# A change to a kernel

A Trainium2 kernel in raw Bass. Each change is traced through the code before it is run; then its result is given, and at the end why.

## The inputs

From the reference program:

~~~python
kernel_name = 'mk_gnn_resnorm_d2_gnn_r32_baa2d3'
~~~

The reference program's inputs, by name, type and shape:

~~~text
x: float32 [3125, 128]
src: int32 [100000]
dst: int32 [100000]
edge_attr_16: float32 [100000, 16]
edge_attr_16_n2: float32 [100000, 16]
L0_gnn_Wq: float32 [128, 64]
L0_gnn_Wang_k: float32 [128, 16]
L0_gnn_Wlin_k: float32 [128, 64]
L0_gnn_W1k: float32 [16, 64]
L0_gnn_b1k: float32 [64]
L0_gnn_W2k: float32 [64, 64]
L0_gnn_Wang_v: float32 [128, 16]
L0_gnn_Wlin_v: float32 [128, 128]
L0_gnn_W1v: float32 [16, 64]
L0_gnn_b1v: float32 [64]
L0_gnn_W2v: float32 [64, 128]
L0_gnn_Wdot: float32 [8, 8]
L0_gnn_Wout: float32 [128, 128]
L1_gnn_W1: float32 [3, 128, 128]
L1_gnn_b1: float32 [3, 128]
L1_gnn_W2: float32 [3, 128, 128]
L1_gnn_b2: float32 [3, 128]
L1_gnn_gamma: float32 [3, 128]
L1_gnn_beta: float32 [3, 128]
~~~

## The kernel

This version passes the check below. Parts that the changes do not touch are left out, as marked.

~~~python
from contextlib import ExitStack
import concourse.bass as bass
from concourse import mybir
F32 = mybir.dt.float32
F16 = mybir.dt.float16
I32 = mybir.dt.int32
BF16 = mybir.dt.bfloat16
ALU = mybir.AluOpType
ACT = mybir.ActivationFunctionType
AX_X = mybir.AxisListType.X
def gnn(nc, x, src, dst, edge_attr, edge_sh, Wq, Wang_k, Wlin_k, W1k, b1k, W2k, Wang_v, Wlin_v, W1v, b1v, W2v,
        Wdot, Wout, L_W1, L_b1, L_W2, L_b2, L_gamma, L_beta, out):
    N, D = x.shape
    E = src.shape[0]
    A = edge_attr.shape[1]
    HID = W1k.shape[1]
    DK = W2k.shape[1]
    HD = Wdot.shape[0]
    H = DK // HD
    DVH = D // H
    L = L_W1.shape[0]
    P = 125
    NB = N // P
    T = E // P
    G = 4
    GE = G * P
    IT = E // (2 * GE)
    CH = 10
    CE = E // CH
    CT = T // CH
    CG = (E // GE) // CH
    CHH = CH * H
    NC = E // GE
    SK = 4
    WA = 20
    NWA = -(-N // WA)
    RA = NC + NWA - 1
    SA = 2 * NC
    QA = SA // SK
    RB = NC + NB - 1
    SB = -(-RB // 16) * 16
    QB = SB // SK
    PW = NB * WA
    GW = 500 // WA
    BIG = -1.0e30
    W = D + H
    NG = [(g, min(4, NB - g)) for g in range(0, NB, 4)]
    assert N == NB * P and E == IT * 2 * GE and RA <= SA and QA <= 128 and E == CH * CE and GW * WA == 4 * P
    ctx = ExitStack()
    with ctx:
        def sb(name, shape, dt=F32):
            return ctx.enter_context(nc.sbuf_tensor(name, shape, dt))
        def sem(name):
            return ctx.enter_context(nc.semaphore(name))
        def dram(name, shape, dt=F32):
            return nc.dram_tensor(name, shape, dt, kind="Internal").ap()
# ... lines 57 to 59 left out
        DUMMY = 4
        adj = dram("adj", (NWA + DUMMY, P, PW), BF16)
        adj_res = dram("adj_res", (NWA + DUMMY, P, PW), BF16)
# ... lines 63 to 74 left out
        Wlk = sb("Wlk", [D, DK])
        Wlv = sb("Wlv", [D, D])
        W1c = sb("W1c", [2 * A, 2 * HID])
        W2kb = sb("W2kb", [2 * HID, DK])
        W2vb = sb("W2vb", [2 * HID, D])
        b1c = sb("b1c", [2 * HID, 1])
        Wang_pad = sb("Wang_pad", [D, 2, 2 * A])
        WangT = sb("WangT", [2 * A, 2, D])
# ... lines 83 to 96 left out
        goal = sb("goal", [1, SA], I32)
# ... lines 98 to 103 left out
        flag_i = sb("flag_i", [1, 2], I32)
        flag_col = sb("flag_col", [100, 1])
        x_nm = sb("x_nm", [P, NB, D])
        idx_src = sb("idx_src", [P, 2, G], I32)
        idx_dst = sb("idx_dst", [P, 2, G], I32)
        es = sb("es", [P, 2, G, 2, A])
        ring = sb("ring", [P, 16, D])
        xg = ring[:, 0:2 * G, :]
        qg = ring[:, 2 * G:3 * G, :].rearrange("p a (b d) -> p (a b) d", b=2)
        radk = sb("radk", [P, 2, G, DK])
        radv = sb("radv", [P, 2, G, D])
        kt = sb("kt", [P, 2, G, DK])
        vo = sb("vo", [P, 2, G, D])
        alpha_em = sb("alpha_em", [P, T * H])
        bufA = sb("bufA", [128, CE])
        bufR = sb("bufR", [128, CE])
# ... lines 120 to 122 left out
        rest = bufA[0:P, GW * PW // 2:GW * PW // 2 + 8 * D].rearrange("p (s e) -> p s e", s=2)
        parts = bufP[0:P, 0:NB * 3 * D].rearrange("p (b w f) -> p b w f", b=NB, w=3)
        yk, yv, hidT = (bufA[:, k * 2 * GE:(k + 1) * 2 * GE].rearrange("p (q e) -> p q e", q=2) for k in range(3))
        al = bufA[0:CHH, :]
        run = bufR[0:CHH, :]
        pen = bufP[0:CHH, 0:CE + 1]
        dst_s = sb("dst_s", [CHH, 1], I32)
# ... lines 130 to 137 left out
        cnt_bf = bufR[0:P, 3500:4000].bitcast(BF16).rearrange("p (s c) -> p s c", s=2)
        cnt_res = bufR[0:P, 4000:4500].bitcast(BF16).rearrange("p (s c) -> p s c", s=2)
# ... lines 140 to 146 left out
        ends = sb("ends", [CHH, 4])
# ... lines 148 to 156 left out
        bank = [ctx.enter_context(nc.psum_tensor(f"bank{i}", [128, 512], F32)) for i in range(8)]
        def rows(buf, n, k):
            return buf[0:n, k * SK * GE:(k + 1) * SK * GE].rearrange("s (k e) -> s k e", k=SK)
# ... lines 160 to 175 left out
        s_idx = [sem(f"s_idx{q}") for q in range(2)]
        s_es = [sem(f"s_es{q}") for q in range(2)]
        s_gx = [sem(f"s_gx{q}") for q in range(2)]
        s_gq = [sem(f"s_gq{q}") for q in range(2)]
        s_vst = [sem(f"s_vst{q}") for q in range(2)]
        s_T, s_gk, s_gv, s_hid, s_E = sem("s_T"), sem("s_gk"), sem("s_gv"), sem("s_hid"), sem("s_E")
        s_sTc, s_xTc, s_hidc, s_radc = sem("s_sTc"), sem("s_xTc"), sem("s_hidc"), sem("s_radc")
        s_y, s_v, s_t1, s_t2, s_al, s_vfree = (sem("s_y"), sem("s_v"), sem("s_t1"), sem("s_t2"), sem("s_al"),
                                               sem("s_vfree"))
        s_afree, s_st = sem("s_afree"), sem("s_st")
        s_pad, s_relaid = sem("s_pad"), sem("s_relaid")
        s_halo, s_dsts, s_alT, s_alc = sem("s_halo"), sem("s_dsts"), sem("s_alT"), sem("s_alc")
        s_endsd, s_endT, s_carT, s_rowE = sem("s_endsd"), sem("s_endT"), sem("s_carT"), sem("s_rowE")
        s_sub, s_exp, s_eT, s_eTc = sem("s_sub"), sem("s_exp"), sem("s_eT"), sem("s_eTc")
        s_vld = [sem(f"s_vld{u}") for u in range(4)]
        s_oh, s_sc, s_mm, s_acc, s_ready = sem("s_oh"), sem("s_sc"), sem("s_mm"), sem("s_acc"), sem("s_ready")
        s_deg0, s_deg, s_degT, s_flag, s_flagT = sem("s_deg0"), sem("s_deg"), sem("s_degT"), sem("s_flag"), sem("s_flagT")
        s_keepr, s_keepT, s_goal = sem("s_keepr"), sem("s_keepT"), sem("s_goal")
        s_ohA, s_bm, s_cnt, s_cbf, s_cres = sem("s_ohA"), sem("s_bm"), sem("s_cnt"), sem("s_cbf"), sem("s_cres")
        s_adst = [sem(f"s_adst{k}") for k in range(2)]
        s_arst = [sem(f"s_arst{k}") for k in range(2)]
# ... lines 197 to 203 left out
        s_out = sem("s_out")
        def done(g):
            return g + 3
        def one_ago(g):
            return g + 2
        def two_ago(g):
            return g + 1
        PASS_A = [s_T, s_hid, s_E, s_sTc, s_xTc, s_hidc, s_radc, s_y, s_al]
        NA = [(d * GW, min(GW, NWA - d * GW)) for d in range(-(-NWA // GW))]
        NGRP = len(NG)
        assert len(NA) == NGRP
        LG = [(l, d) for l in range(L) for d in range(NGRP)]
        block = ctx.enter_context(nc.Block())
        @block.sync
        def _(sp):
            with nc.allow_non_contiguous_dma(reason="one value for each chunk"):
                sp.dma_start(first_dst[:, :], dst.rearrange("(o c e) -> o c e", o=1, e=GE)[:, :, 0]).then_inc(s_fd, 16)
            sp.wait_ge(s_deg0, 1)
            sp.dma_start(deg0.bitcast(I32), dst.rearrange("(p e) -> p e", p=100)).then_inc(s_deg, 16)
            sp.dma_start(deg1.bitcast(I32)[0:99, :], dst[256:256 + 99000].rearrange("(p e) -> p e", p=99)).then_inc(s_deg, 16)
            sp.dma_start(deg1.bitcast(I32)[99:100, 0:E - 99256], dst[99256:E].rearrange("(p e) -> p e", p=1)).then_inc(s_deg, 16)
            sp.dma_start(x_nm[:, :, :], x.rearrange("(b p) f -> p b f", p=P)).then_inc(s_x, 16)
            sp.wait_ge(s_zero, 1)
            loads = [(Wq_sb[:, :], Wq), (Wlk[:, :], Wlin_k), (Wlv[:, :], Wlin_v),
                     (W1c[0:A, 0:HID], W1k), (W1c[0:A, HID:], W1v), (W2kb[0:HID, :], W2k), (W2vb[HID:, :], W2v),
                     (b1c[0:HID, :], b1k.rearrange("(a b) -> a b", b=1)),
                     (b1c[HID:, :], b1v.rearrange("(a b) -> a b", b=1)),
                     (Wang_pad[:, 0, A:], Wang_k), (Wang_pad[:, 1, A:], Wang_v)]
# ... lines 232 to 255 left out
            v_v = v_table.rearrange("(i q p j) f -> i q p (j f)", p=P, q=2, j=G)
            def one(view, i):
                return view[bass.ds(i, 1)] if not isinstance(i, int) else view[i:i + 1]
            def load(i, q):
                sp.dma_start(idx_src[:, q, :], one(src_v, i)[0, q]).then_inc(s_idx[q], 16)
                sp.dma_start(idx_dst[:, q, :], one(dst_v, i)[0, q]).then_inc(s_idx[q], 16)
                sp.dma_start(es[:, q, :, 0, :], one(ea_v, i)[0, q]).then_inc(s_es[q], 16)
                sp.dma_start(es[:, q, :, 1, :], one(sh_v, i)[0, q]).then_inc(s_es[q], 16)
            def store(i, q):
                sp.wait_ge(s_v, 2 * i + q + 1)
                sp.sem_inc(s_pad, 1)
                sp.dma_start(one(v_v, i)[0, q], vo[:, q, :, :].rearrange("p j f -> p (j f)")).then_inc(s_vst[q], 16)
            def stored(i):
                for q in range(2):
                    sp.wait_ge(s_vst[q], 16 * i + 16)
                    sp.sem_inc(s_vfree, 1)
            def put(n, k):
                w = sp.value_load(goal[0:1, bass.ds(n, 1)], min_val=0, max_val=NWA + DUMMY - 1)
                sp.wait_ge(s_cbf, n + 2)
                sp.sem_inc(s_pad, 1)
                sp.dma_start(adj[bass.ds(w, 1)][0], cnt_bf[:, k, :]).then_inc(s_adst[k], 16)
                with sp.If(over):
                    sp.wait_ge(s_cres, n + 1)
                    sp.sem_inc(s_pad, 1)
                    sp.dma_start(adj_res[bass.ds(w, 1)][0], cnt_res[:, k, :]).then_inc(s_arst[k], 16)
                sp.sem_inc(s_pad, 1)
            def put_done(i, k, m):
                sp.wait_ge(s_adst[k], 32 * i + 16 * m + 16)
                sp.sem_inc(s_pad, 1)
                with sp.If(over):
                    sp.wait_ge(s_arst[k], 32 * i + 16 * m + 16)
                    sp.sem_inc(s_pad, 1)
                sp.sem_inc(s_afree, 1)
            sp.wait_ge(s_goal, 1)
            sp.wait_ge(s_flag, 1)
            over = sp.value_load(flag_i[0:1, 0:1], min_val=0, max_val=1)
            sp.sem_inc(s_vfree, 2)
            sp.sem_inc(s_afree, 2)
            for q in range(2):
                load(0, q)
            with sp.Fori(0, IT - 1) as i:
                for q in range(2):
                    g = 2 * i + q
                    sp.wait_ge(s_gx[q], 16 * G * (i + 1))
                    sp.wait_ge(s_gq[q], 16 * G * (i + 1))
                    sp.sem_inc(s_pad, 1)
                    sp.wait_ge(s_T, done(g))
                    sp.sem_inc(s_pad, 1)
                    load(i + 1, q)
                    put(4 * i + 2 * q, 0)
                    put(4 * i + 2 * q + 1, 1)
                    store(i, q)
                    put_done(i, 0, q)
                    put_done(i, 1, q)
                stored(i)
            for q in range(2):
                put(4 * (IT - 1) + 2 * q, 0)
                put(4 * (IT - 1) + 2 * q + 1, 1)
                store(IT - 1, q)
                put_done(IT - 1, 0, q)
                put_done(IT - 1, 1, q)
            stored(IT - 1)
            sp.wait_ge(s_halo, 1)
            sp.wait_ge(s_al, 2 * IT + 2)
            dview = bufR[0:CHH, :].bitcast(I32)
            for c in range(CH):
                sp.dma_start(dview[c * H:(c + 1) * H, :], dst[c * CE:(c + 1) * CE].partition_broadcast(H)).then_inc(s_dsts, 16)
                if c < CH - 1:
                    sp.dma_start(dst_s[c * H:(c + 1) * H, :], dst[(c + 1) * CE:(c + 1) * CE + 1].partition_broadcast(H)).then_inc(s_dsts, 16)
            v_c = v_table.rearrange("(c p j) f -> c p (j f)", p=P, j=G)
            with sp.Fori(0, SB // 4) as i:
                for u in range(4):
                    c = sp.value_load(walkB[0:1, 0, bass.ds(4 * i + u, 1)], min_val=0, max_val=NC - 1)
                    sp.wait_ge(s_sc, 4 * i + u + 1)
                    sp.sem_inc(s_pad, 1)
                    sp.dma_start(ring[:, 4 * u:4 * u + 4, :].rearrange("p j f -> p (j f)"), v_c[bass.ds(c, 1)][0]).then_inc(s_vld[u], 16)
            def residue(n):
                w0, nw = NA[n % NGRP]
                with sp.If(over):
                    sp.wait_ge(s_main, n + 1)
                    sp.dma_start(adj_sb[n % 2][:, 0:nw, :], adj_res[w0:w0 + nw].rearrange("w p c -> p w c")).then_inc(s_ares, 16)
                sp.sem_inc(s_pad, 1)
            for n, (l, d) in enumerate(LG):
# ... lines 339 to 343 left out
                else:
                    sp.wait_ge(s_ready, 1)
                sp.dma_start(adj_sb[n % 2][:, 0:nw, :], adj[w0:w0 + nw].rearrange("w p c -> p w c")).then_inc(s_ald[n % 2], 16)
                if n >= 1:
                    residue(n - 1)
# ... lines 349 to 354 left out
        def _(pool):
            pool.memset(ident[:, :], 0.0).then_inc(s_ident0, 1)
            pool.wait_ge(s_ident0, 1)
            pool.affine_select(out=ident[:, :], in_=ident[:, :], compare_op=ALU.not_equal, fill=1.0, base=0,
                               pattern=[[-1, 128]], channel_multiplier=1).then_inc(s_ident, 1)
            pool.iota(iota_i[:, :], pattern=[[1, P]], base=0, channel_multiplier=0).then_inc(s_iota, 1)
            pool.iota(iota_pair_i[:, :], pattern=[[1, PW]], base=0, channel_multiplier=0).then_inc(s_iota, 1)
            for k, q in enumerate((QA, QB)):
                pool.iota(step_i[k][:, :], pattern=[[q, SK]], base=0, channel_multiplier=1).then_inc(s_iota, 1)
            pool.iota(chunk_i[:, :], pattern=[[1, NC]], base=0, channel_multiplier=0).then_inc(s_iota, 1)
            pool.iota(dummy_i[:, :], pattern=[[0, SA // DUMMY], [1, DUMMY]], base=NWA, channel_multiplier=0).then_inc(s_iota, 1)
            pool.wait_ge(s_steps, 1)
            for rws, table, ci in ((srcR, src, c_i[0]), (dstR, dst, c_i[0]), (dstRB, dst, c_i[1])):
                for k in range(SK):
                    pool.indirect_dma_start(rws[:, k, :].bitcast(I32), None, table.rearrange("(c e) -> c e", e=GE),
                                            bass.IndirectOffsetOnAxis(ap=ci[:, k:k + 1], axis=0)).then_inc(s_rows, 16)
            pool.wait_ge(s_qst, 16)
            with pool.Fori(0, IT) as i:
                for q in range(2):
                    g = 2 * i + q
                    pool.wait_ge(s_idx[q], 32 * i + 32)
                    pool.wait_ge(s_T, two_ago(g))
                    pool.wait_ge(s_al, two_ago(g))
                    pool.sem_inc(s_pad, 1)
                    for j in range(G):
                        pool.indirect_dma_start(xg[:, q * G + j, :], None, x,
                                                bass.IndirectOffsetOnAxis(ap=idx_src[:, q, j:j + 1], axis=0)).then_inc(s_gx[q], 16)
                    for j in range(G):
                        pool.indirect_dma_start(qg[:, q * G + j, :], None, q_table,
                                                bass.IndirectOffsetOnAxis(ap=idx_dst[:, q, j:j + 1], axis=0)).then_inc(s_gq[q], 16)
        @block.scalar
        def _(act):
            for s in (s_sTc, s_xTc, s_hidc, s_radc):
                act.sem_inc(s, 2)
            act.wait_ge(s_wangT, 1)
            act.copy(WangT[:, :, :], bank[7][0:2 * A, 0:2 * D].rearrange("p (w f) -> p w f", w=2)).then_inc(s_wang, 1)
            for k, (g, m) in enumerate(NG):
                act.wait_ge(s_xnT, k + 1)
                act.copy(fT[:, g * P:(g + m) * P], bank[k % 2][:, 0:m * P]).then_inc(s_xn, 1)
            for k, (g, m) in enumerate(NG):
                act.wait_ge(s_qT, k + 1)
                act.copy(h1T[0:DK, g * P:(g + m) * P], bank[2 + k % 2][0:DK, 0:m * P]).then_inc(s_qTc, 1)
            def copies(g, q):
                act.wait_ge(s_T, done(g))
                act.wait_ge(s_hid, two_ago(g))
                act.copy(sT[:, q, :], bank[1][0:2 * A, 0:GE]).then_inc(s_sTc, 1)
                act.wait_ge(s_y, two_ago(g))
                act.copy(xT[:, q, :], bank[0][:, 0:GE]).then_inc(s_xTc, 1)
            def relu(g, q):
                act.wait_ge(s_hid, done(g))
                act.wait_ge(s_E, two_ago(g))
                act.activation(hidT[:, q, :], bank[1][:, 0:GE], ACT.Relu, bias=b1c[:, 0:1]).then_inc(s_hidc, 1)
            def rads(g, q):
                act.wait_ge(s_E, done(g))
                act.wait_ge(s_al, two_ago(g))
                act.copy(radk[:, q, :, :], bank[5][0:P, 256:512].rearrange("p (j k) -> p j k", j=G))
                act.copy(radv[:, q, :, :], bank[7][0:P, :].rearrange("p (j k) -> p j k", j=G)).then_inc(s_radc, 1)
            def narrow(n, k):
                act.wait_ge(s_cnt, n + 2)
                act.wait_ge(s_afree, n + 1)
                act.copy(cnt_bf[:, k, :], cnt[:, k, :]).then_inc(s_cbf, 1)
            act.sem_inc(s_cbf, 1)
            with act.Fori(0, IT) as i:
                for q in range(2):
                    g = 2 * i + q
                    copies(g, q)
                    relu(g, q)
                    narrow(2 * g, 0)
                    rads(g, q)
                    narrow(2 * g + 1, 1)
            for k in range(0, CG):
                if k % 2 == 1:
                    act.wait_ge(s_alT, k + 1)
# ... lines 428 to 431 left out
            base = {"nf": 0}
            def features():
                for k, (g, m) in enumerate(NG):
                    act.wait_ge(s_nfT, base["nf"] + k + 1)
                    act.copy(fT[:, g * P:(g + m) * P], bank[k % 2][:, 0:m * P]).then_inc(s_nfc, 1)
                base["nf"] += len(NG)
            def root(n, sd, var, scale):
                act.wait_ge(s_var, n)
                act.activation(sd, var, ACT.Sqrt, bias=eps[0:sd.shape[0], 0:1], scale=scale).then_inc(s_sd, 1)
            features()
            root(1, st25[:, 2, :], st25[:, 1, :], 1.0 / D)
            for k, (g, m) in enumerate(NG):
                act.wait_ge(s_nfT, NGRP + k + 1)
                act.copy(fT[:, g * P:(g + m) * P], bank[k % 2][:, 0:m * P]).then_inc(s_nfc, 1)
            def split(n, g, m, of):
                act.copy(parts[:, g:g + m, 0, :], of).then_inc(s_hi, 1)
                act.wait_ge(s_r1, n + 1)
                act.copy(parts[:, g:g + m, 1, :], rest[:, n % 2, 0:m * D].rearrange("p (b f) -> p b f", b=m)).then_inc(s_mid, 1)
            for k, (g, m) in enumerate(NG):
                act.wait_ge(s_ready, 1)
# ... lines 452 to 467 left out
        def _(pe):
# ... lines 469 to 474 left out
            pe.matmul(bank[5][0:QA, 0:2 * NC], lhsT=ones[:, 0:QA], rhs=start_row[:, :, :].rearrange("o w c -> o (w c)"),
                      start=True, stop=True).then_inc(s_startB, 1)
            pe.wait_ge(s_degT, 1)
            pe.transpose(bank[6][0:1, 0:100], flag_col[:, :], ident[0:100, 0:100]).then_inc(s_flagT, 1)
# ... lines 479 to 489 left out
            for k, (g, m) in enumerate(NG):
# ... lines 491 to 493 left out
                pe.matmul(bank[2 + k % 2][0:DK, 0:m * P], lhsT=Wq_sb[:, :], rhs=fT[:, g * P:(g + m) * P],
                          start=True, stop=True).then_inc(s_qT, 1)
            pe.wait_ge(s_qTc, len(NG))
            for k, g in enumerate(range(0, NB, 8)):
# ... lines 498 to 515 left out
            pe.wait_ge(s_keepr, 1)
            pe.matmul(bank[6][0:P, 0:SA], lhsT=ones[:, 0:P], rhs=keep_row[:, :], start=True, stop=True).then_inc(s_keepT, 1)
            pe.wait_ge(s_goal, 1)
            def turn(i, q, g):
                pe.wait_ge(s_gx[q], 16 * G * i + 16 * G)
                pe.wait_ge(s_es[q], 32 * i + 32)
                pe.wait_ge(s_xTc, one_ago(g))
                pe.wait_ge(s_hidc, one_ago(g))
                for j in range(G):
                    pe.transpose(bank[1][0:2 * A, j * P:(j + 1) * P], es[:, q, j, :, :].rearrange("p w a -> p (w a)"),
                                 ident[0:P, 0:P])
                for j in range(G):
                    mm = pe.transpose(bank[0][:, j * P:(j + 1) * P], xg[:, q * G + j, :], ident[0:P, 0:P])
                mm.then_inc(s_T, 1)
            def features(q, g):
                pe.wait_ge(s_sTc, done(g))
                pe.wait_ge(s_y, one_ago(g))
                for w in range(2):
                    pe.matmul(bank[2 + w][:, 0:GE], lhsT=WangT[:, w, :], rhs=sT[:, q, :], start=True, stop=True)
                pe.wait_ge(s_hidc, one_ago(g))
                pe.matmul(bank[1][:, 0:GE], lhsT=W1c[:, :], rhs=sT[:, q, :], start=True, stop=True).then_inc(s_hid, 1)
            def edges(q, g):
                pe.wait_ge(s_y, done(g))
                pe.wait_ge(s_hidc, done(g))
                pe.wait_ge(s_al, one_ago(g))
                pe.wait_ge(s_radc, one_ago(g))
                for j in range(G):
                    e = slice(j * P, (j + 1) * P)
                    pe.matmul(bank[5][0:P, 256 + j * DK:256 + (j + 1) * DK], lhsT=hidT[:, q, e], rhs=W2kb[:, :], start=True, stop=True)
                    pe.matmul(bank[7][0:P, j * D:(j + 1) * D], lhsT=hidT[:, q, e], rhs=W2vb[:, :], start=True, stop=True)
                    pe.matmul(bank[5][0:P, j * DK:(j + 1) * DK], lhsT=yk[:, q, e], rhs=Wlk[:, :], start=True, stop=True)
                    mm = pe.matmul(bank[6][0:P, j * D:(j + 1) * D], lhsT=yv[:, q, e], rhs=Wlv[:, :], start=True, stop=True)
                mm.then_inc(s_E, 1)
            def count(n, k):
                pe.wait_ge(s_ohA, n + 1)
                pe.wait_ge(s_cnt, n + 1)
                for j in range(G):
                    mm = pe.matmul(bank[4][0:P, 0:PW], lhsT=ohl[:, k, j, :], rhs=ohp[:, k, j, :], start=(j == 0), stop=(j == G - 1))
                mm.then_inc(s_bm, 1)
            with pe.Fori(0, IT) as i:
                for q in range(2):
                    g = 2 * i + q
                    turn(i, q, g)
                    features(q, g)
                    count(2 * g, 0)
                    edges(q, g)
                    count(2 * g + 1, 1)
            pe.wait_ge(s_relaid, 1)
            for k in range(CG):
                if k >= 2:
# ... lines 566 to 593 left out
            def transposed(k0):
                pe.wait_ge(s_nm, k0)
                for k, (g, m) in enumerate(NG):
                    if k >= 2:
                        pe.wait_ge(s_nfc, base["nf"] + k - 1)
                    for b in range(m):
                        mm = pe.transpose(bank[k % 2][:, b * P:(b + 1) * P], tmp[:, (g + b) * D:(g + b + 1) * D], ident[0:P, 0:P])
                    mm.then_inc(s_nfT, 1)
                base["nf"] += len(NG)
                pe.wait_ge(s_nfc, base["nf"])
# ... lines 604 to 619 left out
            pe.wait_ge(s_nfc, 2 * NGRP)
            pe.wait_ge(s_flag, 1)
            over = pe.value_load(flag_i[0:1, 0:1], min_val=0, max_val=1)
            def products(n, first):
                d = n % NGRP
                o = bank[n % 2][:, 0:NA[d][1] * WA]
                cols = adj_sb[n % 2][:, 0:NA[d][1], :].rearrange("p w (b n) -> p b w n", b=NB)
                for b in range(NB):
                    for w in range(3):
                        mm = pe.matmul(o, lhsT=parts[:, b, w, :], rhs=cols[:, b], start=first and b == 0 and w == 0,
                                       stop=False)
                return mm
            def close(n):
                d = n % NGRP
                return pe.matmul(bank[n % 2][:, 0:NA[d][1] * WA], lhsT=zero_bf[0:P, :],
                                 rhs=adj_sb[n % 2][:, 0:NA[d][1], 0:WA], start=False, stop=True)
            def mlp1(l, k):
                g, m = NG[k]
                pe.wait_ge(s_hT, l * NGRP + k + 1)
                if k >= 2:
                    pe.wait_ge(s_m1c, l * NGRP + k - 1)
                pe.matmul(bank[2 + k % 2][:, 0:m * P], lhsT=LW1[:, l, :], rhs=fT[:, g * P:(g + m) * P], start=True, stop=True).then_inc(s_m1, 1)
            def mlp2(l, k):
                g, m = NG[k]
                pe.wait_ge(s_m1c, l * NGRP + k + 1)
                if k >= 2:
                    pe.wait_ge(s_m2c, l * NGRP + k - 1)
                pe.matmul(bank[4 + k % 2][:, 0:m * P], lhsT=LW2[:, l, :], rhs=h1T[:, g * P:(g + m) * P], start=True, stop=True).then_inc(s_m2, 1)
            for l in range(L):
                pe.wait_ge(s_parts, (l + 1) * NGRP)
                for d in range(NGRP):
                    n = l * NGRP + d
                    pe.wait_ge(s_ald[n % 2], 16 * (n // 2) + 16)
                    if n >= 2:
                        pe.wait_ge(s_hT, n - 1)
                    products(n, True).then_inc(s_main, 1)
                    with pe.If(over):
                        pe.wait_ge(s_ares, 16 * n + 16)
# ... lines 658 to 674 left out
        def _(dve):
            chain = [0]
            def link(ins):
                chain[0] += 1
                ins.then_inc(s_d, 1)
                dve.wait_ge(s_d, chain[0])
# ... lines 681 to 688 left out
            dve.memset(keep_row[:, :], 0.0)
            dve.memset(deg1, 0.0).then_inc(s_deg0, 1)
            dve.memset(W1c[:, :], 0.0)
            dve.memset(W2kb[:, :], 0.0)
            dve.memset(W2vb[:, :], 0.0)
            dve.memset(Wang_pad[:, :, :], 0.0)
            dve.memset(eps[:, :], 1e-5)
            dve.memset(ones[:, :], 1.0)
# ... lines 697 to 702 left out
            C = 12582912.0
            def window(o, of, size, k):
                link(dve.tensor_scalar(o, of, (size - 1) / 2.0, 1.0 / size, ALU.subtract, ALU.mult))
                link(dve.tensor_scalar(o, o, C, None, ALU.add))
                link(dve.tensor_scalar(o, o, C, None, ALU.subtract))
# ... lines 708 to 732 left out
            for k, g in enumerate(range(0, NB, 8)):
                m = min(8, NB - g)
                dve.wait_ge(s_qn, k + 1)
                dve.tensor_copy(qn[:, g * DK:(g + m) * DK], bank[4][0:P, 0:m * DK]).then_inc(s_qnc, 1)
            dve.wait_ge(s_rows, 16 * 3 * SK)
            for k in range(SK):
# ... lines 739 to 767 left out
            def gated(q, g):
                dve.wait_ge(s_xTc, done(g))
                dve.wait_ge(s_hid, done(g))
                dve.wait_ge(s_E, two_ago(g))
                dve.tensor_tensor(yk[:, q, :], xT[:, q, :], bank[2][:, 0:GE], ALU.mult)
                dve.tensor_tensor(yv[:, q, :], xT[:, q, :], bank[3][:, 0:GE], ALU.mult).then_inc(s_y, 1)
            def finish(i, q, g):
                dve.wait_ge(s_radc, done(g))
                dve.tensor_tensor(kt[:, q, :, :], radk[:, q, :, :],
                                  bank[5][0:P, 0:256].rearrange("p (j k) -> p j k", j=G), ALU.mult).then_inc(s_t1, 1)
                dve.wait_ge(s_vfree, g + 1)
                dve.tensor_tensor(vo[:, q, :, :], radv[:, q, :, :],
                                  bank[6][0:P, :].rearrange("p (j k) -> p j k", j=G), ALU.mult).then_inc(s_v, 1)
                dve.wait_ge(s_gq[q], 16 * G * i + 16 * G)
                dve.wait_ge(s_t1, g + 1)
                dve.tensor_tensor(kt[:, q, :, :], kt[:, q, :, :], qg[:, q * G:(q + 1) * G, :], ALU.mult).then_inc(s_t2, 1)
                dve.wait_ge(s_t2, g + 1)
                dve.reduce_sum(alpha_em[:, bass.ds(g * (G * H), G * H)],
                               kt[:, q, :, :].rearrange("p j (h k) -> p (j h) k", h=H), axis=AX_X).then_inc(s_al, 1)
            def mark(n, k):
                dve.wait_ge(s_bm, n + 1)
                for j in range(G):
                    dve.tensor_scalar(ohl[:, k, j, :], iota_p[0:P, :], loA[:, bass.ds(n, 1), j], None, ALU.is_equal)
                    m = dve.tensor_scalar(ohp[:, k, j, :], iota_pair[0:P, :], pairA[:, bass.ds(n, 1), j], None, ALU.is_equal)
                m.then_inc(s_ohA, 1)
            def take(n, k):
                dve.wait_ge(s_bm, n + 3)
                dve.wait_ge(s_cbf, n)
                dve.wait_ge(s_cnt, n + 1)
                dve.scalar_tensor_tensor(out=cnt[:, k, :], in0=cnt[:, 1 - k, :], scalar=keep[:, bass.ds(n, 1)],
                                         in1=bank[4][0:P, 0:PW], op0=ALU.mult, op1=ALU.add).then_inc(s_cnt, 1)
                with dve.If(over):
                    dve.wait_ge(s_cbf, n + 2)
                    dve.wait_ge(s_cnt, n + 2)
                    dve.tensor_tensor(cnt_res[:, k, :], cnt[:, k, :], cnt_bf[:, k, :], ALU.subtract).then_inc(s_cres, 1)
                dve.sem_inc(s_pad, 1)
            over = dve.value_load(flag_i[0:1, 0:1], min_val=0, max_val=1)
            link(dve.memset(cnt, 0.0))
            mark(0, 0)
            with dve.Fori(0, IT) as i:
                for q in range(2):
                    g = 2 * i + q
                    gated(q, g)
                    mark(2 * g + 1, 1)
                    take(2 * g, 0)
                    finish(i, q, g)
                    mark(2 * g + 2, 0)
                    take(2 * g + 1, 1)
            dve.wait_ge(s_al, 2 * IT + 2)
            dve.wait_ge(s_afree, SA + 2)
            dve.wait_ge(s_bm, SA + 2)
            dve.tensor_copy(relaid.rearrange("p (t c h) -> p t c h", c=CH, h=H),
                            alpha_em[:, :].rearrange("p (c t h) -> p t c h", c=CH, h=H)).then_inc(s_relaid, 1)
# ... lines 821 to 835 left out
            FIRST, LAST, INNER, LINK = range(4)
# ... lines 837 to 843 left out
            def part(row, c):
                return row[:, c * H:(c + 1) * H]
# ... lines 846 to 865 left out
            def prepare(i, u):
                st = 4 * i + u
                dve.wait_ge(s_mm, st + 1)
                for j in range(G):
                    dve.tensor_scalar(oh[:, u % 2, j, :], iota_row[0:P, :], dstB[:, bass.ds(st, 1), j], None, ALU.is_equal)
                c = dve.value_load(walkB[0:1, 0, bass.ds(st, 1)], min_val=0, max_val=NC - 1)
                e = alpha_em[:, bass.ds(c * (G * H), G * H)].rearrange("p (j h) -> p j h", j=G)
                dve.tensor_copy(gs[:, u % 2, :, D:W], e)
                dve.wait_ge(s_vld[u], 16 * i + 16)
                dve.tensor_tensor(gs[:, u % 2, :, 0:D].rearrange("p j (h v) -> p j h v", h=H),
                                  ring[:, 4 * u:4 * u + 4, :].rearrange("p j (h v) -> p j h v", h=H),
                                  e.unsqueeze(3).to_broadcast([P, G, H, D // H]), ALU.mult).then_inc(s_sc, 1)
            def add(i, u):
                st = 4 * i + u
                b = dve.value_load(walkB[0:1, 1, bass.ds(st, 1)], min_val=0, max_val=NB - 1)
                dve.wait_ge(s_acc, st + 2)
                dve.wait_ge(s_mm, st + 3)
                o = acc[:, bass.ds(b, 1), :]
                dve.tensor_tensor(o, bank[u % 2][0:P, 0:W].unsqueeze(1), o, ALU.add).then_inc(s_acc, 1)
# ... lines 885 to 891 left out
            def blocks(a):
                return a.rearrange("p (b f) -> p b f", b=NB)
            def spread(a):
                return a.unsqueeze(2).to_broadcast([P, NB, D])
            def layernorm(n, y, o):
                sq = bufR[0:P, 2 * N:2 * N + NB * D]
                link(dve.reduce_sum(st25[:, 0, :], blocks(y), axis=AX_X))
                link(dve.tensor_scalar(st25[:, 0, :], st25[:, 0, :], -1.0 / D, None, ALU.mult))
                link(dve.tensor_tensor(blocks(y), blocks(y), spread(st25[:, 0, :]), ALU.add))
                link(dve.tensor_tensor(sq, y, y, ALU.mult))
                dve.reduce_sum(st25[:, 1, :], blocks(sq), axis=AX_X).then_inc(s_var, 1)
                dve.wait_ge(s_sd, n)
                link(dve.reciprocal(st25[:, 3, :], st25[:, 2, :]))
                dve.tensor_tensor(o, blocks(y), spread(st25[:, 3, :]), ALU.mult).then_inc(s_ready, 1)
# ... lines 906 to 920 left out
            def split(n, g, m, of):
                r = rest[:, n % 2, 0:m * D].rearrange("p (b f) -> p b f", b=m)
                dve.wait_ge(s_hi, n + 1)
                dve.tensor_tensor(r, of, parts[:, g:g + m, 0, :], ALU.subtract).then_inc(s_r1, 1)
                dve.wait_ge(s_mid, n + 1)
                return dve.tensor_tensor(parts[:, g:g + m, 2, :], r, parts[:, g:g + m, 1, :], ALU.subtract)
# ... lines 927 to 965 left out
_INS = ['x', 'src', 'dst', 'edge_attr_16', 'edge_attr_16_n2', 'L0_gnn_Wq', 'L0_gnn_Wang_k', 'L0_gnn_Wlin_k', 'L0_gnn_W1k',
        'L0_gnn_b1k', 'L0_gnn_W2k', 'L0_gnn_Wang_v', 'L0_gnn_Wlin_v', 'L0_gnn_W1v', 'L0_gnn_b1v', 'L0_gnn_W2v', 'L0_gnn_Wdot',
        'L0_gnn_Wout', 'L1_gnn_W1', 'L1_gnn_b1', 'L1_gnn_W2', 'L1_gnn_b2', 'L1_gnn_gamma', 'L1_gnn_beta']
_OUTS = [((3125, 128), 'float32')]
def kernel(**inputs):
# ... lines 971 to 976 left out
    for name in _INS:
        a = _np.ascontiguousarray(inputs[name])
        arrays[f"in_{name}_dram"] = a
        args.append(nc.dram_tensor(f"in_{name}_dram", a.shape, _mybir.dt.from_np(a.dtype), kind="ExternalInput").ap())
    for i, (shape, dtype) in enumerate(_OUTS):
        dt = _mybir.dt.from_np(_np.dtype(dtype))
        args.append(nc.dram_tensor(f"out_{i}_dram", shape, dt, kind="ExternalOutput").ap())
# ... lines 984 to 987 left out
~~~

## The check

Each version is built for the chip and then run in the instruction-level simulator with its race detector on. The run must end, and the outputs must be finite and agree with the reference within bounds. A version can fail by a data race, a semaphore race, a deadlock, NaN or inf, wrong values, a read of memory that it has not written, or a refusal by the build. The simulator fills memory that was never written with NaN and refuses most reads of bytes that still belong to an earlier tile. The race detector takes semaphore waits and drains, with what follows from them, as order. Queue order serves between TensorE's matmuls and transposes, except in the row-tile case below; on another engine it does not order a compute instruction's write after an earlier compute instruction's read, whatever the distance. It also counts as data races, when nothing orders them, two engines on one PSUM bank and 32-partition quadrant, reads included; two matmuls from different row tiles of one tiling mode into one bank and quadrant; and two Pool instructions in which different Q7 cores both read or both write the same 16 partitions, the cores being counted from each operand's start partition. A wait on an engine's compute instruction covers its earlier compute instructions. Most reads of SBUF or PSUM bytes last written under another tensor's name are refused, padding included.

## Change 1, to the kernel above

~~~diff
--- before.py
+++ after.py
@@ -75,8 +75,7 @@
         Wlk = sb("Wlk", [D, DK])
         Wlv = sb("Wlv", [D, D])
         W1c = sb("W1c", [2 * A, 2 * HID])
-        W2kb = sb("W2kb", [2 * HID, DK])
-        W2vb = sb("W2vb", [2 * HID, D])
+        W2c = sb("W2c", [2 * HID, DK + D])
         b1c = sb("b1c", [2 * HID, 1])
         Wang_pad = sb("Wang_pad", [D, 2, 2 * A])
         WangT = sb("WangT", [2 * A, 2, D])
@@ -104,16 +103,15 @@
         flag_i = sb("flag_i", [1, 2], I32)
         flag_col = sb("flag_col", [100, 1])
         x_nm = sb("x_nm", [P, NB, D])
-        idx_src = sb("idx_src", [P, 2, G], I32)
-        idx_dst = sb("idx_dst", [P, 2, G], I32)
+        idx_src = sb("idx_src", [P, NC * G], I32)
+        idx_dst = sb("idx_dst", [P, NC * G], I32)
+        idx_slot = sb("idx_slot", [P, 2, 2 * G], I32)
         es = sb("es", [P, 2, G, 2, A])
         ring = sb("ring", [P, 16, D])
         xg = ring[:, 0:2 * G, :]
         qg = ring[:, 2 * G:3 * G, :].rearrange("p a (b d) -> p (a b) d", b=2)
-        radk = sb("radk", [P, 2, G, DK])
-        radv = sb("radv", [P, 2, G, D])
+        rad = sb("rad", [P, 2, G, DK + D])
         kt = sb("kt", [P, 2, G, DK])
-        vo = sb("vo", [P, 2, G, D])
         alpha_em = sb("alpha_em", [P, T * H])
         bufA = sb("bufA", [128, CE])
         bufR = sb("bufR", [128, CE])
@@ -123,6 +121,7 @@
         rest = bufA[0:P, GW * PW // 2:GW * PW // 2 + 8 * D].rearrange("p (s e) -> p s e", s=2)
         parts = bufP[0:P, 0:NB * 3 * D].rearrange("p (b w f) -> p b w f", b=NB, w=3)
         yk, yv, hidT = (bufA[:, k * 2 * GE:(k + 1) * 2 * GE].rearrange("p (q e) -> p q e", q=2) for k in range(3))
+        vo = bufA[0:P, 3000:3000 + 2 * G * D].rearrange("p (q j f) -> p q j f", q=2, j=G)
         al = bufA[0:CHH, :]
         run = bufR[0:CHH, :]
         pen = bufP[0:CHH, 0:CE + 1]
@@ -182,12 +181,14 @@
         s_sTc, s_xTc, s_hidc, s_radc = sem("s_sTc"), sem("s_xTc"), sem("s_hidc"), sem("s_radc")
         s_y, s_v, s_t1, s_t2, s_al, s_vfree = (sem("s_y"), sem("s_v"), sem("s_t1"), sem("s_t2"), sem("s_al"),
                                                sem("s_vfree"))
+        s_cnt0 = sem("s_cnt0")
         s_afree, s_st = sem("s_afree"), sem("s_st")
         s_pad, s_relaid = sem("s_pad"), sem("s_relaid")
         s_halo, s_dsts, s_alT, s_alc = sem("s_halo"), sem("s_dsts"), sem("s_alT"), sem("s_alc")
         s_endsd, s_endT, s_carT, s_rowE = sem("s_endsd"), sem("s_endT"), sem("s_carT"), sem("s_rowE")
         s_sub, s_exp, s_eT, s_eTc = sem("s_sub"), sem("s_exp"), sem("s_eT"), sem("s_eTc")
         s_vld = [sem(f"s_vld{u}") for u in range(4)]
+        s_cp = sem("s_cp")
         s_oh, s_sc, s_mm, s_acc, s_ready = sem("s_oh"), sem("s_sc"), sem("s_mm"), sem("s_acc"), sem("s_ready")
         s_deg0, s_deg, s_degT, s_flag, s_flagT = sem("s_deg0"), sem("s_deg"), sem("s_degT"), sem("s_flag"), sem("s_flagT")
         s_keepr, s_keepT, s_goal = sem("s_keepr"), sem("s_keepT"), sem("s_goal")
@@ -208,7 +209,8 @@
             return g + 2
         def two_ago(g):
             return g + 1
-        PASS_A = [s_T, s_hid, s_E, s_sTc, s_xTc, s_hidc, s_radc, s_y, s_al]
+        def pair_bank(b):
+            return bank[5 + 2 * b][0:P, :].rearrange("p (j c) -> p j c", j=2)
         NA = [(d * GW, min(GW, NWA - d * GW)) for d in range(-(-NWA // GW))]
         NGRP = len(NG)
         assert len(NA) == NGRP
@@ -225,7 +227,7 @@
             sp.dma_start(x_nm[:, :, :], x.rearrange("(b p) f -> p b f", p=P)).then_inc(s_x, 16)
             sp.wait_ge(s_zero, 1)
             loads = [(Wq_sb[:, :], Wq), (Wlk[:, :], Wlin_k), (Wlv[:, :], Wlin_v),
-                     (W1c[0:A, 0:HID], W1k), (W1c[0:A, HID:], W1v), (W2kb[0:HID, :], W2k), (W2vb[HID:, :], W2v),
+                     (W1c[0:A, 0:HID], W1k), (W1c[0:A, HID:], W1v), (W2c[0:HID, 0:DK], W2k), (W2c[HID:, DK:], W2v),
                      (b1c[0:HID, :], b1k.rearrange("(a b) -> a b", b=1)),
                      (b1c[HID:, :], b1v.rearrange("(a b) -> a b", b=1)),
                      (Wang_pad[:, 0, A:], Wang_k), (Wang_pad[:, 1, A:], Wang_v)]
@@ -256,9 +258,11 @@
             v_v = v_table.rearrange("(i q p j) f -> i q p (j f)", p=P, q=2, j=G)
             def one(view, i):
                 return view[bass.ds(i, 1)] if not isinstance(i, int) else view[i:i + 1]
-            def load(i, q):
-                sp.dma_start(idx_src[:, q, :], one(src_v, i)[0, q]).then_inc(s_idx[q], 16)
-                sp.dma_start(idx_dst[:, q, :], one(dst_v, i)[0, q]).then_inc(s_idx[q], 16)
+            def load_idx(i, q):
+                at = bass.ds((2 * i + q) * G, G)
+                sp.dma_start(idx_src[:, at], one(src_v, i)[0, q]).then_inc(s_idx[q], 16)
+                sp.dma_start(idx_dst[:, at], one(dst_v, i)[0, q]).then_inc(s_idx[q], 16)
+            def load_es(i, q):
                 sp.dma_start(es[:, q, :, 0, :], one(ea_v, i)[0, q]).then_inc(s_es[q], 16)
                 sp.dma_start(es[:, q, :, 1, :], one(sh_v, i)[0, q]).then_inc(s_es[q], 16)
             def store(i, q):
@@ -269,51 +273,22 @@
                 for q in range(2):
                     sp.wait_ge(s_vst[q], 16 * i + 16)
                     sp.sem_inc(s_vfree, 1)
-            def put(n, k):
-                w = sp.value_load(goal[0:1, bass.ds(n, 1)], min_val=0, max_val=NWA + DUMMY - 1)
-                sp.wait_ge(s_cbf, n + 2)
-                sp.sem_inc(s_pad, 1)
-                sp.dma_start(adj[bass.ds(w, 1)][0], cnt_bf[:, k, :]).then_inc(s_adst[k], 16)
-                with sp.If(over):
-                    sp.wait_ge(s_cres, n + 1)
-                    sp.sem_inc(s_pad, 1)
-                    sp.dma_start(adj_res[bass.ds(w, 1)][0], cnt_res[:, k, :]).then_inc(s_arst[k], 16)
-                sp.sem_inc(s_pad, 1)
-            def put_done(i, k, m):
-                sp.wait_ge(s_adst[k], 32 * i + 16 * m + 16)
-                sp.sem_inc(s_pad, 1)
-                with sp.If(over):
-                    sp.wait_ge(s_arst[k], 32 * i + 16 * m + 16)
-                    sp.sem_inc(s_pad, 1)
-                sp.sem_inc(s_afree, 1)
-            sp.wait_ge(s_goal, 1)
-            sp.wait_ge(s_flag, 1)
-            over = sp.value_load(flag_i[0:1, 0:1], min_val=0, max_val=1)
             sp.sem_inc(s_vfree, 2)
-            sp.sem_inc(s_afree, 2)
             for q in range(2):
-                load(0, q)
+                load_idx(0, q)
+                load_es(0, q)
             with sp.Fori(0, IT - 1) as i:
                 for q in range(2):
-                    g = 2 * i + q
-                    sp.wait_ge(s_gx[q], 16 * G * (i + 1))
-                    sp.wait_ge(s_gq[q], 16 * G * (i + 1))
+                    sp.wait_ge(s_idx[q], 32 * i + 32)
                     sp.sem_inc(s_pad, 1)
-                    sp.wait_ge(s_T, done(g))
+                    load_idx(i + 1, q)
+                    sp.wait_ge(s_T, done(2 * i + q))
                     sp.sem_inc(s_pad, 1)
-                    load(i + 1, q)
-                    put(4 * i + 2 * q, 0)
-                    put(4 * i + 2 * q + 1, 1)
+                    load_es(i + 1, q)
                     store(i, q)
-                    put_done(i, 0, q)
-                    put_done(i, 1, q)
                 stored(i)
             for q in range(2):
-                put(4 * (IT - 1) + 2 * q, 0)
-                put(4 * (IT - 1) + 2 * q + 1, 1)
                 store(IT - 1, q)
-                put_done(IT - 1, 0, q)
-                put_done(IT - 1, 1, q)
             stored(IT - 1)
             sp.wait_ge(s_halo, 1)
             sp.wait_ge(s_al, 2 * IT + 2)
@@ -322,6 +297,8 @@
                 sp.dma_start(dview[c * H:(c + 1) * H, :], dst[c * CE:(c + 1) * CE].partition_broadcast(H)).then_inc(s_dsts, 16)
                 if c < CH - 1:
                     sp.dma_start(dst_s[c * H:(c + 1) * H, :], dst[(c + 1) * CE:(c + 1) * CE + 1].partition_broadcast(H)).then_inc(s_dsts, 16)
+            sp.wait_ge(s_flag, 1)
+            over = sp.value_load(flag_i[0:1, 0:1], min_val=0, max_val=1)
             v_c = v_table.rearrange("(c p j) f -> c p (j f)", p=P, j=G)
             with sp.Fori(0, SB // 4) as i:
                 for u in range(4):
@@ -375,13 +352,16 @@
                     pool.wait_ge(s_idx[q], 32 * i + 32)
                     pool.wait_ge(s_T, two_ago(g))
                     pool.wait_ge(s_al, two_ago(g))
+                    pool.tensor_copy(idx_slot[:, q, 0:G], idx_src[:, bass.ds(g * G, G)])
+                    pool.tensor_copy(idx_slot[:, q, G:2 * G], idx_dst[:, bass.ds(g * G, G)]).then_inc(s_cp, 1)
+                    pool.wait_ge(s_cp, g + 1)
                     pool.sem_inc(s_pad, 1)
                     for j in range(G):
                         pool.indirect_dma_start(xg[:, q * G + j, :], None, x,
-                                                bass.IndirectOffsetOnAxis(ap=idx_src[:, q, j:j + 1], axis=0)).then_inc(s_gx[q], 16)
+                                                bass.IndirectOffsetOnAxis(ap=idx_slot[:, q, j:j + 1], axis=0)).then_inc(s_gx[q], 16)
                     for j in range(G):
                         pool.indirect_dma_start(qg[:, q * G + j, :], None, q_table,
-                                                bass.IndirectOffsetOnAxis(ap=idx_dst[:, q, j:j + 1], axis=0)).then_inc(s_gq[q], 16)
+                                                bass.IndirectOffsetOnAxis(ap=idx_slot[:, q, G + j:G + j + 1], axis=0)).then_inc(s_gq[q], 16)
         @block.scalar
         def _(act):
             for s in (s_sTc, s_xTc, s_hidc, s_radc):
@@ -407,21 +387,54 @@
             def rads(g, q):
                 act.wait_ge(s_E, done(g))
                 act.wait_ge(s_al, two_ago(g))
-                act.copy(radk[:, q, :, :], bank[5][0:P, 256:512].rearrange("p (j k) -> p j k", j=G))
-                act.copy(radv[:, q, :, :], bank[7][0:P, :].rearrange("p (j k) -> p j k", j=G)).then_inc(s_radc, 1)
-            def narrow(n, k):
+                for b in range(2):
+                    r = act.copy(rad[:, q, 2 * b:2 * b + 2, :], pair_bank(b)[:, :, 0:DK + D])
+                r.then_inc(s_radc, 1)
+            over = {}
+            def put(n, k):
+                w = act.value_load(goal[0:1, bass.ds(n, 1)], min_val=0, max_val=NWA + DUMMY - 1)
+                act.wait_ge(s_cbf, n + 2)
+                act.sem_inc(s_pad, 1)
+                act.dma_start(adj[bass.ds(w, 1)][0], cnt_bf[:, k, :]).then_inc(s_adst[k], 16)
+                with act.If(over["reg"]):
+                    act.wait_ge(s_cres, n + 1)
+                    act.sem_inc(s_pad, 1)
+                    act.dma_start(adj_res[bass.ds(w, 1)][0], cnt_res[:, k, :]).then_inc(s_arst[k], 16)
+                act.sem_inc(s_pad, 1)
+            act.wait_ge(s_goal, 1)
+            act.wait_ge(s_flag, 1)
+            over["reg"] = act.value_load(flag_i[0:1, 0:1], min_val=0, max_val=1)
+            act.sem_inc(s_cbf, 1)
+            act.wait_ge(s_cnt0, 1)
+            for k in range(2):
+                act.dma_start(adj[NWA + 2 + k], cnt_bf[:, k, :]).then_inc(s_adst[k], 16)
+                act.dma_start(adj_res[NWA + 2 + k], cnt_res[:, k, :]).then_inc(s_arst[k], 16)
+            def slot(i, q, first, last):
+                g = 2 * i + q
+                relu(g, q)
+                if not first:
+                    narrow_put(2 * g - 1, 1, g - 1)
+                if not last:
+                    copies(g + 1, 1 - q)
+                narrow_put(2 * g, 0, g)
+                rads(g, q)
+            def narrow_put(n, k, m):
                 act.wait_ge(s_cnt, n + 2)
-                act.wait_ge(s_afree, n + 1)
+                act.wait_ge(s_adst[k], 16 * m + 16)
                 act.copy(cnt_bf[:, k, :], cnt[:, k, :]).then_inc(s_cbf, 1)
-            act.sem_inc(s_cbf, 1)
-            with act.Fori(0, IT) as i:
+                put(n, k)
+            copies(0, 0)
+            slot(0, 0, True, False)
+            slot(0, 1, False, False)
+            with act.Fori(1, IT - 1) as i:
                 for q in range(2):
-                    g = 2 * i + q
-                    copies(g, q)
-                    relu(g, q)
-                    narrow(2 * g, 0)
-                    rads(g, q)
-                    narrow(2 * g + 1, 1)
+                    slot(i, q, False, False)
+            slot(IT - 1, 0, False, False)
+            slot(IT - 1, 1, False, True)
+            narrow_put(SA - 1, 1, NC - 1)
+            for k in range(2):
+                act.wait_ge(s_adst[k], 16 * NC + 16)
+            act.sem_inc(s_afree, 1)
             for k in range(0, CG):
                 if k % 2 == 1:
                     act.wait_ge(s_alT, k + 1)
@@ -541,9 +554,8 @@
                 pe.wait_ge(s_radc, one_ago(g))
                 for j in range(G):
                     e = slice(j * P, (j + 1) * P)
-                    pe.matmul(bank[5][0:P, 256 + j * DK:256 + (j + 1) * DK], lhsT=hidT[:, q, e], rhs=W2kb[:, :], start=True, stop=True)
-                    pe.matmul(bank[7][0:P, j * D:(j + 1) * D], lhsT=hidT[:, q, e], rhs=W2vb[:, :], start=True, stop=True)
-                    pe.matmul(bank[5][0:P, j * DK:(j + 1) * DK], lhsT=yk[:, q, e], rhs=Wlk[:, :], start=True, stop=True)
+                    pe.matmul(pair_bank(j // 2)[:, j % 2, 0:DK + D], lhsT=hidT[:, q, e], rhs=W2c[:, :], start=True, stop=True)
+                    pe.matmul(pair_bank(j // 2)[:, j % 2, DK + D:], lhsT=yk[:, q, e], rhs=Wlk[:, :], start=True, stop=True)
                     mm = pe.matmul(bank[6][0:P, j * D:(j + 1) * D], lhsT=yv[:, q, e], rhs=Wlv[:, :], start=True, stop=True)
                 mm.then_inc(s_E, 1)
             def count(n, k):
@@ -552,14 +564,20 @@
                 for j in range(G):
                     mm = pe.matmul(bank[4][0:P, 0:PW], lhsT=ohl[:, k, j, :], rhs=ohp[:, k, j, :], start=(j == 0), stop=(j == G - 1))
                 mm.then_inc(s_bm, 1)
-            with pe.Fori(0, IT) as i:
+            def slot(i, q, last):
+                g = 2 * i + q
+                features(q, g)
+                count(2 * g, 0)
+                if not last:
+                    turn(i + q, 1 - q, g + 1)
+                edges(q, g)
+                count(2 * g + 1, 1)
+            turn(0, 0, 0)
+            with pe.Fori(0, IT - 1) as i:
                 for q in range(2):
-                    g = 2 * i + q
-                    turn(i, q, g)
-                    features(q, g)
-                    count(2 * g, 0)
-                    edges(q, g)
-                    count(2 * g + 1, 1)
+                    slot(i, q, False)
+            slot(IT - 1, 0, False)
+            slot(IT - 1, 1, True)
             pe.wait_ge(s_relaid, 1)
             for k in range(CG):
                 if k >= 2:
@@ -689,8 +707,7 @@
             dve.memset(keep_row[:, :], 0.0)
             dve.memset(deg1, 0.0).then_inc(s_deg0, 1)
             dve.memset(W1c[:, :], 0.0)
-            dve.memset(W2kb[:, :], 0.0)
-            dve.memset(W2vb[:, :], 0.0)
+            dve.memset(W2c[:, :], 0.0)
             dve.memset(Wang_pad[:, :, :], 0.0)
             dve.memset(eps[:, :], 1e-5)
             dve.memset(ones[:, :], 1.0)
@@ -773,10 +790,12 @@
                 dve.tensor_tensor(yv[:, q, :], xT[:, q, :], bank[3][:, 0:GE], ALU.mult).then_inc(s_y, 1)
             def finish(i, q, g):
                 dve.wait_ge(s_radc, done(g))
-                dve.tensor_tensor(kt[:, q, :, :], radk[:, q, :, :],
-                                  bank[5][0:P, 0:256].rearrange("p (j k) -> p j k", j=G), ALU.mult).then_inc(s_t1, 1)
+                for b in range(2):
+                    r = dve.tensor_tensor(kt[:, q, 2 * b:2 * b + 2, :], rad[:, q, 2 * b:2 * b + 2, 0:DK],
+                                          pair_bank(b)[:, :, DK + D:], ALU.mult)
+                r.then_inc(s_t1, 1)
                 dve.wait_ge(s_vfree, g + 1)
-                dve.tensor_tensor(vo[:, q, :, :], radv[:, q, :, :],
+                dve.tensor_tensor(vo[:, q, :, :], rad[:, q, :, DK:],
                                   bank[6][0:P, :].rearrange("p (j k) -> p j k", j=G), ALU.mult).then_inc(s_v, 1)
                 dve.wait_ge(s_gq[q], 16 * G * i + 16 * G)
                 dve.wait_ge(s_t1, g + 1)
@@ -790,7 +809,7 @@
                     dve.tensor_scalar(ohl[:, k, j, :], iota_p[0:P, :], loA[:, bass.ds(n, 1), j], None, ALU.is_equal)
                     m = dve.tensor_scalar(ohp[:, k, j, :], iota_pair[0:P, :], pairA[:, bass.ds(n, 1), j], None, ALU.is_equal)
                 m.then_inc(s_ohA, 1)
-            def take(n, k):
+            def take(n, k, m):
                 dve.wait_ge(s_bm, n + 3)
                 dve.wait_ge(s_cbf, n)
                 dve.wait_ge(s_cnt, n + 1)
@@ -799,22 +818,27 @@
                 with dve.If(over):
                     dve.wait_ge(s_cbf, n + 2)
                     dve.wait_ge(s_cnt, n + 2)
+                    dve.wait_ge(s_arst[k], 16 * m + 16)
                     dve.tensor_tensor(cnt_res[:, k, :], cnt[:, k, :], cnt_bf[:, k, :], ALU.subtract).then_inc(s_cres, 1)
                 dve.sem_inc(s_pad, 1)
             over = dve.value_load(flag_i[0:1, 0:1], min_val=0, max_val=1)
             link(dve.memset(cnt, 0.0))
+            dve.memset(cnt_bf, 0.0)
+            link(dve.memset(cnt_res, 0.0))
+            dve.sem_inc(s_cnt0, 1)
             mark(0, 0)
             with dve.Fori(0, IT) as i:
                 for q in range(2):
                     g = 2 * i + q
                     gated(q, g)
+                    take(2 * g, 0, g)
                     mark(2 * g + 1, 1)
-                    take(2 * g, 0)
+                    mark(2 * g + 2, 0)
                     finish(i, q, g)
-                    mark(2 * g + 2, 0)
-                    take(2 * g + 1, 1)
+                    take(2 * g + 1, 1, g)
             dve.wait_ge(s_al, 2 * IT + 2)
-            dve.wait_ge(s_afree, SA + 2)
+            dve.wait_ge(s_afree, 1)
+            dve.wait_ge(s_vfree, 2 * IT + 2)
             dve.wait_ge(s_bm, SA + 2)
             dve.tensor_copy(relaid.rearrange("p (t c h) -> p t c h", c=CH, h=H),
                             alpha_em[:, :].rearrange("p (c t h) -> p t c h", c=CH, h=H)).then_inc(s_relaid, 1)
~~~

### Trace

1. Hunks in order.
 - `W2kb`/`W2vb` become `W2c` [128, 192].
 - `idx_src`/`idx_dst` grow to [P, NC*G], and `idx_slot` is new.
 - `radk`/`radv` become `rad`; `vo` moves to `bufA` columns 3000:4024.
 - `s_cnt0` and `s_cp` are new; `PASS_A` goes; `pair_bank` maps banks 5 and 7.
 - SP: `load` splits into `load_idx` and `load_es`; `put`/`put_done` leave; `over` is read later.
 - Pool: two copies into `idx_slot` before the gathers.
 - ACT: takes `put`, primes `s_adst[k]` and `s_arst[k]` with one DMA each, is pipelined by `slot`, and ends with one `s_afree` increment.
 - PE: `edges` uses `pair_bank`; `turn(g+1)` moves before `edges(g)`.
 - DVE: `W2c` memset; `finish` by pairs; `take` waits on `s_arst`; memsets of `cnt_bf` and `cnt_res`; new order; waits on `s_afree` 1 and `s_vfree` 2*IT+2.

2. Shapes. Four groups of DK fill 256 columns, so DK=64; four of D fill 512, so D=128. `pair_bank` rows are 256 wide: 192 for `W2c` products and 64 for `yk`. Each output stays in one bank. All are single matmuls with start=True, so cleared bits harm no partial sum. `W2c` is zeroed and then loaded after `s_zero` in its two diagonal blocks, so the off-diagonal products vanish. Values agree.

3. Size. The DMA of 99000 elements plus a tail puts E near 100000: NC=200, IT=100, T=800, SA=400, CE=10000. The index tables add about 6.3 KB and `vo` frees 4 KB, so growth is about 2.3 KB. The total cannot be formed from the printed lines.

4. Is `vo` in `bufA` free? `yk, yv, hidT` end at column 3000 and `vo` ends at 4024. Other aliases lie in omitted lines (partly left out: kernel). After the loop, DVE waits `s_vfree >= 2*IT+2` = 202. SP gives 2 plus 200, each after an `s_vst` wait, so stores finish before `relaid`.

5. Index path. `load_idx(i+1, q)` follows `wait_ge(s_idx[q], 32*i+32)`, so no later DMA can fill an earlier count. Pool copies at g overwrite the slot of g-2. Its waits `s_T >= g+1` and `s_al >= g+1` mean turn(g-2) and finish(g-2) ended, and those waited for both gathers. `s_cp >= g+1` covers both copies before descriptors read them. Both copies start at partition 0, so each Q7 core keeps its partitions. Closed.

6. PE/ACT pipeline. turn(g+1) overwrites banks 0 and 1: `s_xTc >= g+3` shows copies(g) ended, and `s_hidc >= g+3` shows relu(g) ended. copies(g+1) overwrites `sT` and `xT` of g-1 after `s_hid >= g+2` and `s_y >= g+2`. features(g+1) waits `s_sTc >= g+4` before reusing bank 1. Banks 5 and 7: DVE reads only after `s_radc` on the second ACT copy, and edges(g+1) waits `s_al` and `s_radc` of g. No two engines meet on a bank.

7. Deadlock in slot g? turn(g+1) needs the Pool gather, which needs finish(g-1), already past. `load_es` for turn(2i+2) follows stored(i-1) and turn(2i); for turn(2i+3) it follows store(i,0), which needs finish(2i). take(2g) needs count(2g), which needs mark(2g) and take(2g-1), both in slot g-1. rads(g) needs edges(g), which needs gated(g) and relu(g). First trip: copies(0,0) meets turn(0,0,0). Last trip: slot(99,1) skips turn, and ACT ends with n=399. No cycle.

8. `s_adst` counts. narrow_put(0,0,0) waits 16, the priming DMA. narrow_put(2g,0,g) waits 16g+16, the prime plus g puts. narrow_put(2g-1,1,g-1) waits 16g, the prime plus g-1 puts. narrow_put(399,1,199) waits 3200. The end waits 3216, all 201. One DMA per semaphore is in flight. Primes write rows NWA+2 and NWA+3; the dummy pattern gives row NWA+2 to even n (k=0) and NWA+3 to odd n (k=1), so the `s_adst[k]` wait also orders those rewrites.

9. `s_arst` counts. If `over` is 1, take(2g,0,g) waits 16g+16, which fits. At the end ACT waits only `s_adst`; the old `put_done` waited for `s_arst[k]` under `If(over)`, and that wait left with its block. No printed `s_arst` wait covers the final two `adj_res` DMAs. `over` compares destinations 256 apart; the average degree is about 32, so 0 is likely and that branch is probably skipped.

10. What does `over` 0 do to the primes? `act.dma_start(adj_res[NWA + 2 + k], cnt_res[:, k, :]).then_inc(s_arst[k], 16)` is unconditional. Its only printed waits sit inside `with dve.If(over):`. With the branch skipped, nothing printed waits for these two DMAs.

11. Who overwrites their source? `cnt_res` is `bufR[0:P, 4000:4500]`. After the loop SP writes `dview = bufR[0:CHH, :]` by DMA, columns 0:10000, the same bytes on the low partitions. Its waits are `s_halo` and `s_al`. `s_afree` carries `s_adst` of both slots, never `s_arst`.

12. Could later `s_adst` completions on the ACT queue supply the order? The Trainium skill's DMA page ("DMA: Bandwidth & Descriptors") says completion is not FIFO per issuing engine, and that the order a kernel author has is the DMA's own completion semaphore. The same page says a later descriptor on one engine's ring implies that earlier reads there finished. Equal shapes would use the same engines, so physical harm is improbable. The check takes semaphore waits as order, however, and none names these reads. Whether it credits the queue is not settled by the printed lines.

13. `memset(cnt_bf)` and the linked `memset(cnt_res)` precede `s_cnt0`, so the primes read written bytes. No NaN source appears. `PASS_A` has no printed user.

14. Weighing. Arithmetic, pipeline, banks and counts hold. The weak place is `s_arst`: with `over` 0 no wait names the priming reads of `cnt_res` before the later write of `bufR`; with `over` 1 none names the last `adj_res` copies. Either would be reported as a data race. The forecast is that race, with real doubt because the primes are issued long before the rewrite on a queue whose later DMAs are awaited.

Verdict before the run: it fails with a data race (chance of passing: 45 in 100).

### Result

The version failed with a semaphore race.

~~~text
SemaphoreRace: The program ends on core 0 but no engine of the core is ordered after these semaphore increments. Wait for each on core 0 before the program ends (a plain Pool drain also waits for Pool's own DMAs):
  semaphore $196 s_arst0: Activation (I-728) (incremented it to 16)
  semaphore $197 s_arst1: Activation (I-730) (incremented it to 16)
~~~

## Trying a fix

Step 10 found it: `s_arst0` (semaphore $196, I-728) and `s_arst1` ($197, I-730) reach 16 through Activation's priming DMAs, unawaited when `over` is 0. An unconditional wait at the primes mends this; a conditional final wait for 16 * NC + 16 mends step 9's tail.

~~~diff
--- before.py
+++ after.py
@@ -410,4 +410,6 @@
                 act.dma_start(adj[NWA + 2 + k], cnt_bf[:, k, :]).then_inc(s_adst[k], 16)
                 act.dma_start(adj_res[NWA + 2 + k], cnt_res[:, k, :]).then_inc(s_arst[k], 16)
+            for k in range(2):
+                act.wait_ge(s_arst[k], 16)
             def slot(i, q, first, last):
                 g = 2 * i + q
@@ -435,4 +437,8 @@
             for k in range(2):
                 act.wait_ge(s_adst[k], 16 * NC + 16)
+            with act.If(over["reg"]):
+                for k in range(2):
+                    act.wait_ge(s_arst[k], 16 * NC + 16)
+                act.sem_inc(s_pad, 1)
             act.sem_inc(s_afree, 1)
             for k in range(0, CG):
~~~

Activation now waits for both primes whichever way the branch goes, and its later `s_radc` and `s_afree` increments carry that order to the reuse of `bufR`. The primes need only `s_cnt0`, so no cycle arises. With `over` 1, one prime and NC puts per slot give 16 * NC + 16, or 3216 with NC at 200. The report names no other semaphore; a wrong value checked only afterwards is the remaining risk, and a small one. Chance of passing: 88 in 100.

The patched version passed the check.

The pass confirms the wait beside the primes on the path with `over` 0, which cures the fault; nothing was run on a chip. The `over` 1 block is not proven. The first wait holds Activation's following work until both priming copies into `adj_res` have landed. "The primes need only `s_cnt0`" is false: Activation waits for `s_goal` and `s_flag` before them too.

## Why change 1 failed

The message states the rule for these two DMA increments: some engine must be ordered after them before the program ends. Before the change, increments and waits both stood under `If(over)`.

On a chip, only the checker objects in this run: by the DMA page a semaphore write lands after every earlier write of its SDMA engine, and later `s_adst` copies of the same shape, issued on the same queue, are waited for.

The trace in hindsight. Step 10 reached the deciding fact: "With the branch skipped, nothing printed waits for these two DMAs." Steps 11 and 12 then went looking for a later access to the bytes of `cnt_res`, and the verdict became a data race. It was assumed that an unawaited DMA matters only through its data. The check as stated lists a semaphore race beside a data race, and that needs no later reader or writer.

No run reports the `bufR` race, so step 14 was too firm in saying that either case would be reported as a data race. Step 12 left open whether the checker credits the queue, and the message does not settle it.

The `over` 1 gap of step 9 is real in the printed code and was not run: for each k the last wait on `s_arst[k]` is for 16 * NC, one copy short, and the `adj_res` copy of `put(399, 1)` is issued after every `adj` copy, so no `s_adst` wait covers it. The patched version waits for both cases. The counts 202, 3200 and 3216 recount correctly.

To carry over. When a DMA's increment of a semaphore, such as that of a priming DMA, stands outside a runtime condition and the semaphore's waits all stand under it, follow the path where the condition is false and check that some engine is ordered after that increment before the program ends.
